# A change to a kernel

A Trainium2 kernel in raw Bass. Each change is traced through the code before it is run; then its result is given, and at the end why.

## The inputs

From the reference program:

~~~python
kernel_name = 'mk_gnn_preln_d4_gnn_r32_5c0426'
~~~

The reference program's inputs, by name, type and shape:

~~~text
x: float32 [3125, 128]
src: int32 [100000]
dst: int32 [100000]
L0_gnn_W: float32 [128, 128]
L0_gnn_b: float32 [128]
L1_gnn_Ws: float32 [3, 128, 128]
L1_gnn_Wd: float32 [3, 128, 128]
L1_gnn_att_s: float32 [3, 4, 32]
L1_gnn_att_d: float32 [3, 4, 32]
L1_gnn_b: float32 [3, 128]
L2_gnn_M_w: float32 [128, 256]
L2_gnn_M_b: float32 [128]
L2_gnn_U_w: float32 [128, 1664]
L2_gnn_U_b: float32 [128]
L2_gnn_bn_gamma: float32 [128]
L2_gnn_bn_beta: float32 [128]
L3_gnn_W1_neigh: float32 [128, 128]
L3_gnn_W1_root: float32 [128, 128]
L3_gnn_b1: float32 [128]
L3_gnn_W2_neigh: float32 [128, 128]
L3_gnn_W2_root: float32 [128, 128]
L3_gnn_b2: float32 [128]
~~~

## The kernel

This version passes the check below. Parts that the changes do not touch are left out, as marked.

~~~python
from contextlib import ExitStack
import concourse.bass as bass
from concourse import mybir
ALU = mybir.AluOpType
ACT = mybir.ActivationFunctionType
F32 = mybir.dt.float32
BF16 = mybir.dt.bfloat16
I32 = mybir.dt.int32
P = 128
D = 128
H = 4
C = D // H
HC = C + 1
GATW = H * HC
BIG = 1.5e38
NEG_SLOPE, GAT_EPS = 0.2, 1e-16
LN_EPS, BN_EPS, STD_EPS, PNA_DELTA = 1e-5, 1e-5, 1e-30, 2.5
MEAN0, GAT, PNA, MEAN1, MEAN2 = "mean0", "gat", "pna", "mean1", "mean2"
KINDS = [MEAN0, GAT, GAT, GAT, PNA, MEAN1, MEAN2]
GAT_FIRST, PNA_PASS, OUT_PASS = 1, 4, 6
NORMED = [0, 1, 4, 5]
SLOTS = 4
ROWS_SLOTS = 2
class Pass:
    def __init__(self, number, kind, lane, before):
        self.number, self.kind = number, kind
        self.steps = 7 if kind == PNA else 14
        self.groups = lane // self.steps
        self.rounds = self.groups // SLOTS
        self.table_w = H * HC + 2 * H if kind == GAT else D
        self.step_w = {PNA: 3 * D, GAT: self.table_w}.get(kind, D)
        self.gather_at = D if kind == PNA else 0
        self.state_w = {PNA: 4 * D, GAT: GATW + H}.get(kind, D)
        self.ops = 1 if kind in (MEAN0, MEAN1, MEAN2) else 2
        self.updates = self.groups * self.steps * self.ops
        b = before
        self.gathers0 = b.gathers0 + b.rounds * b.steps * 16 if b else 0
        self.groups0 = b.groups0 + b.groups if b else 0
        self.steps0 = (b.steps0 + b.updates if b else 0) + 1
        self.rows0 = b.rows0 + b.groups // ROWS_SLOTS * 16 if b else 0
        self.small0 = b.small0 + (12 * b.groups if b.kind == GAT else 0) if b else 0
        self.exps0 = b.exps0 + (b.groups if b.kind == GAT else 0) if b else 0
    def gathered(self, rnd):
        return self.gathers0 + self.steps * 16 + rnd * (self.steps * 16)
    def updated(self, rnd, s):
        n = self.steps * self.ops
        return rnd * (SLOTS * n) + (self.steps0 + (s + 1) * n)
def build(nc, x, src, dst, W0, b0, Ws, Wd, att_s, att_d, gat_b, M_w, M_b, U_w, U_b, gamma, beta,
          W1n, W1r, b1, W2n, W2r, b2, out):
    N, E = x.shape[0], src.shape[0]
    NT = 25
    NP = N // NT
    NN = P * NT
    LANE = 784
    EP = P * LANE
    LAST_LANE = E - (P - 1) * LANE
    HI = NN // P
    assert N == NP * NT and NP <= P and 0 < LAST_LANE <= LANE and LANE % (14 * SLOTS) == 0
    passes = []
    for n, kind in enumerate(KINDS):
        passes.append(Pass(n, kind, LANE, passes[-1] if passes else None))
    GMAX = max(SLOTS * p.steps * p.step_w for p in passes)
    RMAX = max(ROWS_SLOTS * p.steps * p.state_w for p in passes)
    TW = max(p.table_w for p in passes)
    with ExitStack() as ctx:
        def sb(name, shape, dt=F32):
            return ctx.enter_context(nc.sbuf_tensor(name, shape, dt))
        def ps(name, shape):
            return ctx.enter_context(nc.psum_tensor(name, shape, F32))
        def sem(name):
            return ctx.enter_context(nc.semaphore(name))
        table_d = {w: nc.dram_tensor(f"table{w}", (NN, w), F32).ap() for w in {p.table_w for p in passes}}
        rows_d = {w: nc.dram_tensor(f"rows{w}", (EP, w), F32).ap() for w in {p.state_w for p in passes}}
        start_ad_d = nc.dram_tensor("start_ad", (EP + NN, H), F32).ap()
        degree_d = nc.dram_tensor("degree", (NN,), F32).ap()
        start_d = nc.dram_tensor("start", (NN,), F32).ap()
        last_d = nc.dram_tensor("last", (NN,), F32).ap()
        xt = sb("xt", [P, NT, D])
        hT = sb("hT", [P, NT, P])
        root = sb("root", [P, NT, D])
        ring = sb("ring", [P, GMAX + RMAX])
        side = sb("side", [P, max(LANE * H, NT * (GATW + H))])
        pick = sb("pick", [P, NN])
        src_i = sb("src_i", [P, LANE], I32)
        dst_i = sb("dst_i", [P, LANE], I32)
        lo_hi = sb("lo_hi", [P, 2, LANE])
        keep = sb("keep", [P, 2, LANE])
        fresh = sb("fresh", [P, LANE])
        src_win = sb("src_win", [P, SLOTS, 14], I32)
        keep_win = sb("keep_win", [P, SLOTS, 2, 14])
        onehot = sb("onehot", [P, 2, 14, P + HI], BF16)
        iota_lo = sb("iota_lo", [P, P])
        zeros_b = sb("zeros_b", [P, P], BF16)
        ident = sb("ident", [P, P])
        ones = sb("ones", [P, P])
        before = sb("before", [P, P])
        lane_last = sb("lane_last", [P, 2])
        node_id = sb("node_id", [P, NT])
        same = sb("same", [P, 2, P])
        dlast = sb("dlast", [P, 2, P])
        dfirst_i = sb("dfirst_i", [P, 1], I32)
        hist = sb("hist", [HI, P])
        deg = sb("deg", [P, NT])
# ... lines 104 to 106 left out
        has = sb("has", [P, NT])
# ... lines 108 to 110 left out
        amp = sb("amp", [P, NT])
# ... lines 112 to 128 left out
        lane_x = sb("lane_x", [P, 4, P])
        lane_s = sb("lane_s", [P, 4, P])
        lane_e = sb("lane_e", [P, 2, P])
        Z = sb("Z", [P, 4 * D])
        sm = sb("sm", [P, 3, NT, 2 * H])
        rden = sb("rden", [P, NT, H])
        aggT = sb("aggT", [P, 2, 4 * P])
        bn = sb("bn", [P, 3, D])
        psT = [ps(f"psT{i}", [P, 512]) for i in range(2)]
        psY = [ps(f"psY{i}", [P, 512]) for i in range(2)]
        psL = ps("psL", [P, 512])
        psZ = ps("psZ", [P, 512])
        psH = ps("psH", [P, 512])
        psS = ps("psS", [P, 512])
# ... lines 143 to 145 left out
        w_d = flat[:, 16 * D:19 * D].rearrange("p (l d) -> p l d", d=D)
        att_sb = flat[:, 19 * D:25 * D].rearrange("p (a l d) -> p a l d", l=3, d=D)
        part_i = ring[:, 0:LANE].bitcast(I32)
        def gathered_rows(p, s):
            n = p.steps * p.step_w
            return ring[:, s * n:(s + 1) * n].rearrange("p (k w) -> p k w", w=p.step_w)
        def state_rows(p, r):
            n = p.steps * p.state_w
            return ring[:, GMAX + r * n:GMAX + (r + 1) * n].rearrange("p (k w) -> p k w", w=p.state_w)
        def ytab(p):
            return ring[:, 0:NT * p.table_w].rearrange("p (t w) -> p t w", w=p.table_w)
        u = ring[:, NT * TW:NT * (TW + D)].rearrange("p (t w) -> p t w", w=D)
        bc_start = ring[:, 3400:3400 + NN]
        bc_last = ring[:, 3400 + NN:3400 + 2 * NN]
        assert 3400 + 2 * NN <= GMAX
        def ends(p):
            return ring[:, 0:NT * p.state_w].rearrange("p (t w) -> p t w", w=p.state_w)
        def pick_t(t):
            return pick[:].rearrange("q (p t) -> q t p", t=NT)[:, t, :]
        ad_lane = side[:, 0:LANE * H].rearrange("p (j h) -> p j h", h=H)
# ... lines 166 to 168 left out
        src_in, dst_in, x_in = sem("src_in"), sem("dst_in"), sem("x_in")
        w_in = sem("w_in")
        zero_in = sem("zero_in")
        const_rdy = sem("const_rdy")
# ... lines 173 to 181 left out
        y_ps, y_rdy = sem("y_ps"), sem("y_rdy")
        table_out = sem("table_out")
        ad_scattered = sem("ad_scattered")
        ad_in, ad_first_in = sem("ad_in"), sem("ad_first_in")
        gathered = [sem(f"gathered{s}") for s in range(SLOTS)]
        gate = sem("gate")
        src_rdy, keep_rdy = sem("src_rdy"), sem("keep_rdy")
        updated = sem("updated")
        small = sem("small")
        exp_in, exp_rdy = sem("exp_in"), sem("exp_rdy")
        sq_rdy = sem("sq_rdy")
        rows_out = [sem(f"rows_out{r}") for r in range(ROWS_SLOTS)]
        onehot_rdy, counted = sem("onehot_rdy"), sem("counted")
# ... lines 195 to 228 left out
        def _(sp):
# ... lines 230 to 233 left out
            sp.wait_ge(cleared, 2)
            sp.dma_start(src_i[0:P - 1, :], src[0:(P - 1) * LANE].rearrange("(p j) -> p j", j=LANE)).then_inc(src_in, 16)
            sp.dma_start(src_i[P - 1:P, 0:LAST_LANE],
                         src[(P - 1) * LANE:E].rearrange("(a j) -> a j", a=1)).then_inc(src_in, 16)
            sp.wait_ge(cleared, 3)
            sp.dma_start(xt[0:NP, :, :], x.rearrange("(p t) d -> p t d", t=NT)).then_inc(x_in, 16)
            for to, frm in loads:
                sp.dma_start(to, frm).then_inc(w_in, 16)
            sp.wait_ge(cleared, 4)
            sp.dma_start(start_ad_d[0:EP, :].rearrange("(p j) h -> p (j h)", p=P),
                         side[:, 0:LANE * H]).then_inc(zero_in, 16)
            for p in passes:
                sp.wait_ge(y_rdy, 2 * NT * (p.number + 1))
                sp.dma_start(table_d[p.table_w].rearrange("(p t) w -> p t w", t=NT), ytab(p)).then_inc(table_out, 16)
                if p.kind == GAT:
                    sp.wait_ge(ad_scattered, 16 * NT * (p.number - GAT_FIRST + 1))
                    sp.dma_start(ad_lane, start_ad_d[0:EP, :].rearrange("(p j) h -> p j h", p=P)).then_inc(ad_in, 16)
                lanes = rows_d[p.state_w].rearrange("(p j) w -> p j w", j=LANE)
                def store(rnd):
                    for s in range(SLOTS):
                        sp.wait_ge(updated, p.updated(rnd, s))
                        sp.dma_start(lanes[:, bass.ds(rnd * (SLOTS * p.steps) + s * p.steps, p.steps), :],
                                     state_rows(p, s % ROWS_SLOTS)).then_inc(rows_out[s % ROWS_SLOTS], 16)
                with sp.Fori(0, p.rounds, 1) as rnd:
                    store(rnd)
                if p.number == 0:
                    sp.wait_ge(hist_rdy, 1)
                    sp.dma_start(degree_d.rearrange("(a b) -> a b", b=P), hist[:]).then_inc(hist_out, 16)
                    sp.wait_ge(hist_out, 16)
# ... lines 263 to 266 left out
                    sp.wait_ge(seg_out, 32)
                    sp.dma_start(bc_start, start_d.partition_broadcast(P)).then_inc(seg_in, 16)
                    sp.dma_start(bc_last, last_d.partition_broadcast(P)).then_inc(seg_in, 16)
            sp.wait_ge(done, 1)
            sp.dma_start(out.rearrange("(p t) d -> p t d", t=NT), xt[0:NP, :, :]).then_inc(stored, 16)
# ... lines 272 to 277 left out
        def _(pool):
# ... lines 279 to 291 left out
            for p in passes:
                g = p.number - GAT_FIRST
                if p.kind == GAT:
# ... lines 295 to 298 left out
                    for t in range(NT):
                        pool.indirect_dma_start(out=start_ad_d, out_offset=bass.IndirectOffsetOnAxis(
                            ap=start_i[:, t:t + 1], axis=0), in_=ytab(p)[:, t, GATW + H:GATW + 2 * H],
                            in_offset=None).then_inc(ad_scattered, 16)
                pool.wait_ge(table_out, 16 * (p.number + 1))
                table = table_d[p.table_w]
                if p.kind == GAT:
                    pool.indirect_dma_start(out=ad_first[:, 0:p.table_w], out_offset=None, in_=table,
                                            in_offset=bass.IndirectOffsetOnAxis(ap=dfirst_i[:, 0:1], axis=0)
                                            ).then_inc(ad_first_in, 16)
                    pool.wait_ge(ad_scattered, 16 * NT * (g + 1))
                def gather(rnd):
                    for s in range(SLOTS):
                        pool.wait_ge(src_rdy, rnd * SLOTS + (p.groups0 + s + 1))
                        if type(rnd) is not int:
                            pool.sem_inc(gate, 1)
                        if type(rnd) is not int or rnd > 0:
                            pool.wait_ge(updated, p.updated(rnd - 1, s))
                            if type(rnd) is not int:
                                pool.sem_inc(gate, 1)
                        rows = gathered_rows(p, s)
                        for k in range(p.steps):
                            pool.indirect_dma_start(
                                out=rows[:, k, p.gather_at:p.gather_at + p.table_w], out_offset=None, in_=table,
                                in_offset=bass.IndirectOffsetOnAxis(ap=src_win[:, s, k:k + 1], axis=0)
                            ).then_inc(gathered[s], 16)
                gather(0)
                with pool.Fori(1, p.rounds, 1) as rnd:
                    gather(rnd)
                pool.wait_ge(index_rdy, 2)
                for r in range(ROWS_SLOTS):
                    pool.wait_ge(rows_out[r], p.rows0 + p.groups // ROWS_SLOTS * 16)
                pool.wait_ge(laneT_ps, p.number + 1)
                for t in range(NT):
                    pool.indirect_dma_start(out=ends(p)[:, t, :], out_offset=None, in_=rows_d[p.state_w],
# ... lines 334 to 336 left out
        def _(act):
# ... lines 338 to 340 left out
            for p in passes:
                if p.number in NORMED:
                    norm += 1
                    act.wait_ge(var_rdy, norm)
                    nc.scalar.activation(rstd[:], mv[:, :, 1], ACT.Sqrt, bias=eps[:, 0:1]).then_inc(std_rdy, 1)
                for b in range(7):
                    k = min(4, NT - 4 * b)
                    act.wait_ge(hT_ps, 7 * p.number + b + 1)
                    nc.scalar.activation(hT[:, 4 * b:4 * b + k, :],
                                         psT[b % 2][:, 0:k * P].rearrange("f (t n) -> f t n", n=P),
                                         ACT.Relu).then_inc(hT_rdy, 1)
                def window(rnd, s):
                    at = bass.ds(rnd * (SLOTS * p.steps) + s * p.steps, p.steps)
                    z = s % SLOTS
                    nc.scalar.copy(src_win[:, z, 0:p.steps], src_i[:, at]).then_inc(src_rdy, 1)
                    nc.scalar.copy(keep_win[:, z, :, 0:p.steps], keep[:, :, at]).then_inc(keep_rdy, 1)
                def group(rnd, s, final):
                    if not (final and s >= SLOTS - 2):
                        if type(rnd) is not int or rnd > 0 or s >= 2:
                            act.wait_ge(gathered[(s - 2) % SLOTS], p.gathered(rnd if s >= 2 else rnd - 1))
                            act.wait_ge(updated, p.updated(rnd, s - 2))
                        window(rnd, s + 2)
                    if p.kind == GAT:
                        act.wait_ge(small, rnd * (12 * SLOTS) + (p.small0 + 12 * s + 9))
                        nc.scalar.activation(cw_b[:], d_b[:], ACT.Exp).then_inc(exp_rdy, 1)
                    if p.kind == PNA:
                        rows = gathered_rows(p, s)
                        act.wait_ge(gathered[s], p.gathered(rnd))
                        nc.scalar.activation(rows[:, :, 0:D], rows[:, :, D:2 * D], ACT.Square).then_inc(sq_rdy, 1)
                        nc.scalar.mul(rows[:, :, 2 * D:3 * D], rows[:, :, D:2 * D], -1.0).then_inc(sq_rdy, 1)
                if p.number:
                    act.wait_ge(updated, p.steps0 - 1)
                window(0, 0)
                window(0, 1)
                for s in range(SLOTS):
                    group(0, s, False)
                with act.Fori(1, p.rounds - 1, 1) as rnd:
                    for s in range(SLOTS):
# ... lines 379 to 381 left out
                if p.number == 0:
                    act.wait_ge(ln_in, 1)
                    nc.scalar.activation(amp[:], deg[:], ACT.Ln, bias=1.0).then_inc(ln_rdy, 1)
                if p.kind == GAT:
                    g = p.number - GAT_FIRST
# ... lines 387 to 402 left out
        def _(pe):
            pe.wait_ge(const_rdy, 5)
            pe.wait_ge(w_in, 16 * len(loads))
            for b in range(4):
                if b >= 2:
                    pe.wait_ge(wT_rdy, b - 1)
                for k in range(4):
                    ins = nc.tensor.transpose(psT[b % 2][:, k * P:(k + 1) * P], w_raw[:, 4 * b + k, :], ident[:])
                ins.then_inc(wT_ps, 1)
            pe.wait_ge(dl_rdy, 1)
            nc.tensor.transpose(psL[:, 0:P], dlast[:, 0, :], ident[:]).then_inc(dl_ps, 1)
            pe.wait_ge(wT_rdy, 4)
            for p in passes:
                g = p.number - GAT_FIRST
                pe.wait_ge(u_rdy, p.number + 1)
                for b in range(7):
                    if b >= 2:
                        pe.wait_ge(hT_rdy, 7 * p.number + b - 1)
                    for t in range(4 * b, min(4 * b + 4, NT)):
                        ins = nc.tensor.transpose(psT[b % 2][:, (t % 4) * P:(t % 4 + 1) * P], u[:, t, :], ident[:])
# ... lines 423 to 425 left out
                for t in range(NT):
                    pe.wait_ge(hT_rdy, 7 * p.number + t // 4 + 1)
                    if t >= 2:
                        pe.wait_ge(y_rdy, 2 * NT * p.number + 2 * (t - 1))
                    nc.tensor.matmul(psY[t % 2][:, 0:w.shape[1]], hT[:, t, :], w, start=True, stop=True).then_inc(y_ps, 1)
                if p.number == 0:
                    pe.wait_ge(cleared, 5)
                    nc.tensor.matmul(psH[0:HI, 0:P], zeros_b[:, 0:HI], zeros_b[:], start=True, stop=False,
                                     skip_group_check=True)
                    def count(rnd):
                        for s in range(SLOTS):
                            pe.wait_ge(onehot_rdy, rnd * (2 * SLOTS) + 2 * (s + 1))
                            for k in range(p.steps):
                                ins = nc.tensor.matmul(psH[0:HI, 0:P], onehot[:, s % 2, k, P:P + HI],
                                                       onehot[:, s % 2, k, 0:P], start=False, stop=False,
                                                       skip_group_check=True)
                            ins.then_inc(counted, 1)
                    with pe.Fori(0, p.rounds, 1) as rnd:
                        count(rnd)
                    nc.tensor.matmul(psH[0:HI, 0:P], zeros_b[:, 0:HI], zeros_b[:], start=False, stop=True,
                                     skip_group_check=True).then_inc(counted, 1)
                    pe.wait_ge(sums_rdy, 1)
                    nc.tensor.matmul(psS[:, 0:1], before[:], tmp[:, 0, NT - 1:NT], start=True, stop=True).then_inc(base_ps, 1)
                    pe.wait_ge(pick_rdy, 1)
                    for t in range(NT):
                        ins = nc.tensor.matmul(psS[:, 32 + t:33 + t], pick_t(t), ones[:, 0:1], start=True, stop=True)
                    ins.then_inc(cross_ps, 1)
                parts = {GAT: 3, PNA: 4}.get(p.kind, 1)
                if p.kind == GAT:
                    pe.wait_ge(laneL_rdy, 3 * (g + 1))
                else:
                    pe.wait_ge(updated, p.updated(p.rounds - 1, SLOTS - 1))
# ... lines 458 to 503 left out
        def _(dve):
            v = nc.vector
            chain = [0]
            def link(ins):
                chain[0] += 1
                ins.then_inc(dve_chain, 1)
                dve.wait_ge(dve_chain, chain[0])
            def over_heads(a, n):
                return a.unsqueeze(len(a.shape)).broadcast_to(list(a.shape) + [n])
            def over_feats(a):
                return a.unsqueeze(2).broadcast_to([P, NT, D])
            def over_tiles(a):
                return a.unsqueeze(1).broadcast_to([P, NT, D])
# ... lines 517 to 548 left out
                for n in range(3):
                    link(v.reduce_sum(w_att[:, n, D + H * k:D + H * (k + 1)],
                                      att_sb[:, k, n, :].rearrange("p (h c) -> p h c", h=H), mybir.AxisListType.X))
            dve.wait_ge(x_in, 16)
            norm = 0
            for p in passes:
                g = p.number - GAT_FIRST
                if p.number in NORMED:
# ... lines 557 to 569 left out
                y = ytab(p)
                if p.kind == GAT:
                    link(v.memset(y[:, :, C:GATW:HC], 1.0))
                for t in range(NT):
                    dve.wait_ge(y_ps, NT * p.number + t + 1)
                    pt = psY[t % 2]
                    if p.kind == GAT:
                        v.tensor_copy(y[:, t, 0:GATW].rearrange("p (h c) -> p h c", h=H)[:, :, 0:C],
                                      pt[:, 0:D].rearrange("p (h c) -> p h c", h=H)).then_inc(y_rdy, 1)
                        v.tensor_copy(y[:, t, GATW:GATW + 2 * H], pt[:, D:D + 2 * H]).then_inc(y_rdy, 1)
                    elif p.kind == MEAN0:
                        v.tensor_copy(y[:, t, :], pt[:, 0:D]).then_inc(y_rdy, 1)
                        v.tensor_copy(root[:, t, :], pt[:, 0:D]).then_inc(y_rdy, 1)
                    else:
                        bias = {PNA: BM, MEAN1: B1, MEAN2: B2}[p.kind]
                        v.tensor_copy(y[:, t, :], pt[:, 0:D]).then_inc(y_rdy, 1)
                        v.tensor_tensor(root[:, t, :], pt[:, D:2 * D], rowb[:, bias, :], ALU.add).then_inc(y_rdy, 1)
                if p.kind == GAT:
                    dve.wait_ge(ad_in, 16 * (g + 1))
                    link(v.tensor_tensor(ad_lane, ad_lane, over_heads(fresh[:], H), ALU.mult))
                    dve.wait_ge(ad_first_in, 16 * (g + 1))
# ... lines 591 to 595 left out
                if p.number:
                    for r in range(ROWS_SLOTS):
                        dve.wait_ge(rows_out[r], p.rows0)
                dve.wait_ge(table_out, 16 * (p.number + 1))
                v.memset(state_rows(p, 1)[:, p.steps - 1, :], 0.0).then_inc(updated, 1)
                def group(rnd, s):
                    rows, r = gathered_rows(p, s), s % ROWS_SLOTS
                    state = state_rows(p, r)
                    prev = [state_rows(p, 1 - r)[:, p.steps - 1, :]] + [state[:, k, :] for k in range(p.steps - 1)]
                    n0 = p.steps0 + s * p.steps * p.ops
                    at = rnd * (SLOTS * p.steps * p.ops)
                    if p.number == 0:
                        if type(rnd) is not int or rnd > 0 or s >= 2:
                            dve.wait_ge(counted, rnd * SLOTS + (s - 1))
                        for c, (a, n) in enumerate(((0, P), (P, HI))):
                            digit = lo_hi[:, c, bass.ds(rnd * (SLOTS * p.steps) + s * p.steps, p.steps)]
# ... lines 612 to 621 left out
                        def after(n):
                            dve.wait_ge(small, sat + (s0 + n))
# ... lines 624 to 653 left out
                    elif p.kind == PNA:
                        dve.wait_ge(sq_rdy, rnd * (2 * SLOTS) + 2 * (s + 1))
                        for k in range(p.steps):
                            dve.wait_ge(updated, at + (n0 + 2 * k - (1 if s or k or type(rnd) is not int or rnd else 0)))
                            v.scalar_tensor_tensor(state[:, k, 0:2 * D], prev[k][:, 0:2 * D], kw[:, 0, k:k + 1],
                                                   rows[:, k, 0:2 * D], ALU.mult, ALU.add).then_inc(updated, 1)
                            dve.wait_ge(updated, at + (n0 + 2 * k))
                            v.scalar_tensor_tensor(state[:, k, 2 * D:4 * D], prev[k][:, 2 * D:4 * D], kw[:, 1, k:k + 1],
                                                   rows[:, k, D:3 * D], ALU.min, ALU.max).then_inc(updated, 1)
                    else:
                        for k in range(p.steps):
                            dve.wait_ge(updated, at + (n0 + k))
                            v.scalar_tensor_tensor(state[:, k, :], prev[k], kw[:, 0, k:k + 1], rows[:, k, :],
                                                   ALU.mult, ALU.add).then_inc(updated, 1)
                for s in range(SLOTS):
                    group(0, s)
                with dve.Fori(1, p.rounds, 1) as rnd:
                    for s in range(SLOTS):
                        group(rnd, s)
                dve.wait_ge(updated, p.updated(p.rounds - 1, SLOTS - 1))
                if p.number == 0:
                    dve.wait_ge(counted, p.groups + 1)
                    v.tensor_copy(hist[:], psH[0:HI, 0:P]).then_inc(hist_rdy, 1)
                    dve.wait_ge(deg_in, 16)
                    v.tensor_copy(tmp[:, 3, :], deg[:]).then_inc(ln_in, 1)
# ... lines 679 to 681 left out
                    link(v.tensor_scalar(last[:], tmp[:, 0, :], psS[:, 0:1], None, ALU.add))
                    v.tensor_tensor(start[:], last[:], deg[:], ALU.subtract).then_inc(seg_rdy, 1)
                    dve.wait_ge(seg_rdy, 1)
                    v.tensor_scalar(last[:], last[:], -1.0, None, ALU.add).then_inc(seg_rdy, 1)
# ... lines 686 to 696 left out
                    link(v.reciprocal(tmp[:, 2, :], tmp[:, 2, :]))
                    link(v.tensor_tensor(hrec[:], tmp[:, 2, :], has[:], ALU.mult))
                    dve.wait_ge(ln_rdy, 1)
                    link(v.tensor_scalar(att[:], amp[:], 1e-30, None, ALU.add))
                    link(v.reciprocal(att[:], att[:]))
                    link(v.tensor_scalar(att[:], att[:], PNA_DELTA, None, ALU.mult))
                    link(v.tensor_scalar(amp[:], amp[:], 1.0 / PNA_DELTA, None, ALU.mult))
                    dve.wait_ge(seg_in, 32)
                    link(v.tensor_scalar(pick[:], bc_start, lane_last[:, 0:1], None, ALU.is_le))
                    link(v.scalar_tensor_tensor(pick[:], bc_last, lane_last[:, 0:1], pick[:], ALU.is_gt, ALU.mult))
                    v.scalar_tensor_tensor(pick[:], bc_last, lane_last[:, 1:2], pick[:], ALU.is_le, ALU.mult).then_inc(pick_rdy, 1)
                    dve.wait_ge(cross_ps, 1)
                    link(v.tensor_scalar(cbias[:], psS[:, 32:32 + NT], -1.0, BIG, ALU.add, ALU.mult))
# ... lines 710 to 829 left out
_INS = ["x", "src", "dst", "L0_gnn_W", "L0_gnn_b", "L1_gnn_Ws", "L1_gnn_Wd", "L1_gnn_att_s", "L1_gnn_att_d", "L1_gnn_b",
        "L2_gnn_M_w", "L2_gnn_M_b", "L2_gnn_U_w", "L2_gnn_U_b", "L2_gnn_bn_gamma", "L2_gnn_bn_beta",
        "L3_gnn_W1_neigh", "L3_gnn_W1_root", "L3_gnn_b1", "L3_gnn_W2_neigh", "L3_gnn_W2_root", "L3_gnn_b2"]
def kernel(**inputs):
# ... lines 834 to 839 left out
    for name in _INS:
        a = _np.ascontiguousarray(inputs[name])
        arrays[f"in_{name}_dram"] = a
        args.append(nc.dram_tensor(f"in_{name}_dram", a.shape, _mybir.dt.from_np(a.dtype), kind="ExternalInput").ap())
    x = inputs["x"]
    args.append(nc.dram_tensor("out_0_dram", tuple(x.shape), _mybir.dt.float32, kind="ExternalOutput").ap())
# ... lines 846 to 849 left out
~~~

## The check

Each version is built for the chip and then run in the instruction-level simulator with its race detector on. The run must end, and the outputs must be finite and agree with the reference within bounds. A version can fail by a data race, a semaphore race, a deadlock, NaN or inf, wrong values, a read of memory that it has not written, or a refusal by the build. The simulator fills memory that was never written with NaN and refuses most reads of bytes that still belong to an earlier tile.

## Change 1, to the kernel above

~~~diff
--- before.py
+++ after.py
@@ -5,6 +5,7 @@
 ACT = mybir.ActivationFunctionType
 F32 = mybir.dt.float32
 BF16 = mybir.dt.bfloat16
+F16 = mybir.dt.float16
 I32 = mybir.dt.int32
 P = 128
 D = 128
@@ -25,6 +26,8 @@
     def __init__(self, number, kind, lane, before):
         self.number, self.kind = number, kind
         self.steps = 7 if kind == PNA else 14
+        self.by_pe = self.steps // 7
+        self.by_dma = self.steps - self.by_pe
         self.groups = lane // self.steps
         self.rounds = self.groups // SLOTS
         self.table_w = H * HC + 2 * H if kind == GAT else D
@@ -34,14 +37,15 @@
         self.ops = 1 if kind in (MEAN0, MEAN1, MEAN2) else 2
         self.updates = self.groups * self.steps * self.ops
         b = before
-        self.gathers0 = b.gathers0 + b.rounds * b.steps * 16 if b else 0
+        self.gathers0 = b.gathers0 + b.rounds * b.by_dma * 16 if b else 0
         self.groups0 = b.groups0 + b.groups if b else 0
         self.steps0 = (b.steps0 + b.updates if b else 0) + 1
         self.rows0 = b.rows0 + b.groups // ROWS_SLOTS * 16 if b else 0
+        self.src_bc0 = b.src_bc0 + b.groups // 2 * 16 if b else 0
         self.small0 = b.small0 + (12 * b.groups if b.kind == GAT else 0) if b else 0
         self.exps0 = b.exps0 + (b.groups if b.kind == GAT else 0) if b else 0
     def gathered(self, rnd):
-        return self.gathers0 + self.steps * 16 + rnd * (self.steps * 16)
+        return self.gathers0 + self.by_dma * 16 + rnd * (self.by_dma * 16)
     def updated(self, rnd, s):
         n = self.steps * self.ops
         return rnd * (SLOTS * n) + (self.steps0 + (s + 1) * n)
@@ -51,6 +55,7 @@
     NT = 25
     NP = N // NT
     NN = P * NT
+    MID = N // 2
     LANE = 784
     EP = P * LANE
     LAST_LANE = E - (P - 1) * LANE
@@ -72,6 +77,7 @@
         table_d = {w: nc.dram_tensor(f"table{w}", (NN, w), F32).ap() for w in {p.table_w for p in passes}}
         rows_d = {w: nc.dram_tensor(f"rows{w}", (EP, w), F32).ap() for w in {p.state_w for p in passes}}
         start_ad_d = nc.dram_tensor("start_ad", (EP + NN, H), F32).ap()
+        pe_src_d = nc.dram_tensor("pe_src_d", (2, 2 * LANE // 14 * P), F16).ap()
         degree_d = nc.dram_tensor("degree", (NN,), F32).ap()
         start_d = nc.dram_tensor("start", (NN,), F32).ap()
         last_d = nc.dram_tensor("last", (NN,), F32).ap()
@@ -83,12 +89,10 @@
         pick = sb("pick", [P, NN])
         src_i = sb("src_i", [P, LANE], I32)
         dst_i = sb("dst_i", [P, LANE], I32)
-        lo_hi = sb("lo_hi", [P, 2, LANE])
         keep = sb("keep", [P, 2, LANE])
         fresh = sb("fresh", [P, LANE])
         src_win = sb("src_win", [P, SLOTS, 14], I32)
         keep_win = sb("keep_win", [P, SLOTS, 2, 14])
-        onehot = sb("onehot", [P, 2, 14, P + HI], BF16)
         iota_lo = sb("iota_lo", [P, P])
         zeros_b = sb("zeros_b", [P, P], BF16)
         ident = sb("ident", [P, P])
@@ -97,7 +101,6 @@
         lane_last = sb("lane_last", [P, 2])
         node_id = sb("node_id", [P, NT])
         same = sb("same", [P, 2, P])
-        dlast = sb("dlast", [P, 2, P])
         dfirst_i = sb("dfirst_i", [P, 1], I32)
         hist = sb("hist", [HI, P])
         deg = sb("deg", [P, NT])
@@ -132,8 +135,10 @@
         Z = sb("Z", [P, 4 * D])
         sm = sb("sm", [P, 3, NT, 2 * H])
         rden = sb("rden", [P, NT, H])
-        aggT = sb("aggT", [P, 2, 4 * P])
         bn = sb("bn", [P, 3, D])
+        table_s = sb("table_s", [P, NT, 3, TW], BF16)
+        src_bc = sb("src_bc", [P, 2, 2 * P], F16)
+        node_c = sb("node_c", [P, NT])
         psT = [ps(f"psT{i}", [P, 512]) for i in range(2)]
         psY = [ps(f"psY{i}", [P, 512]) for i in range(2)]
         psL = ps("psL", [P, 512])
@@ -146,6 +151,13 @@
         w_d = flat[:, 16 * D:19 * D].rearrange("p (l d) -> p l d", d=D)
         att_sb = flat[:, 19 * D:25 * D].rearrange("p (a l d) -> p a l d", l=3, d=D)
         part_i = ring[:, 0:LANE].bitcast(I32)
+        lo_hi = pick[:, 0:2 * LANE].rearrange("p (a j) -> p a j", a=2)
+        onehot = side[:].bitcast(BF16)[:, 0:2 * 14 * (P + HI)].rearrange("p (a k w) -> p a k w", a=2, k=14)
+        dlast = lane_s[:, 0:2, :]
+        pe_src = Z[0:2 * LANE // 14, 0:P].bitcast(F16).rearrange("k (v p) -> k v p", p=P)
+        def is_src_of(p):
+            at = side[:, 0:NT * P] if p.kind == PNA else hT[:].rearrange("f t n -> f (t n)")
+            return at.bitcast(BF16).rearrange("p (t e) -> p t e", t=NT)
         def gathered_rows(p, s):
             n = p.steps * p.step_w
             return ring[:, s * n:(s + 1) * n].rearrange("p (k w) -> p k w", w=p.step_w)
@@ -158,6 +170,9 @@
         bc_start = ring[:, 3400:3400 + NN]
         bc_last = ring[:, 3400 + NN:3400 + 2 * NN]
         assert 3400 + 2 * NN <= GMAX
+        aggT = ring[:, NT * 4 * D:NT * 4 * D + 8 * P].rearrange("p (a w) -> p a w", a=2)
+        rest = ring[:, NT * (TW + D):NT * (2 * TW + D)].rearrange("p (t w) -> p t w", w=TW)
+        assert NT * (2 * TW + D) <= GMAX and NT * 4 * D + 8 * P <= GMAX + RMAX
         def ends(p):
             return ring[:, 0:NT * p.state_w].rearrange("p (t w) -> p t w", w=p.state_w)
         def pick_t(t):
@@ -185,6 +200,12 @@
         ad_in, ad_first_in = sem("ad_in"), sem("ad_first_in")
         gathered = [sem(f"gathered{s}") for s in range(SLOTS)]
         gate = sem("gate")
+        pe_src_ps, pe_src_rdy, pe_src_out = sem("pe_src_ps"), sem("pe_src_rdy"), sem("pe_src_out")
+        pe_cols = sem("pe_cols")
+        src_bc_in = [sem(f"src_bc_in{z}") for z in range(2)]
+        is_src_rdy = sem("is_src_rdy")
+        fetched, fetched_rdy = sem("fetched"), sem("fetched_rdy")
+        hi_rdy, rest_rdy, mid_rdy, split_rdy = sem("hi_rdy"), sem("rest_rdy"), sem("mid_rdy"), sem("split_rdy")
         src_rdy, keep_rdy = sem("src_rdy"), sem("keep_rdy")
         updated = sem("updated")
         small = sem("small")
@@ -242,6 +263,9 @@
             sp.wait_ge(cleared, 4)
             sp.dma_start(start_ad_d[0:EP, :].rearrange("(p j) h -> p (j h)", p=P),
                          side[:, 0:LANE * H]).then_inc(zero_in, 16)
+            sp.wait_ge(pe_src_rdy, 2)
+            sp.dma_start(pe_src_d.rearrange("v (k p) -> k v p", p=P), pe_src).then_inc(pe_src_out, 16)
+            sp.wait_ge(pe_src_out, 16)
             for p in passes:
                 sp.wait_ge(y_rdy, 2 * NT * (p.number + 1))
                 sp.dma_start(table_d[p.table_w].rearrange("(p t) w -> p t w", t=NT), ytab(p)).then_inc(table_out, 16)
@@ -249,13 +273,25 @@
                     sp.wait_ge(ad_scattered, 16 * NT * (p.number - GAT_FIRST + 1))
                     sp.dma_start(ad_lane, start_ad_d[0:EP, :].rearrange("(p j) h -> p j h", p=P)).then_inc(ad_in, 16)
                 lanes = rows_d[p.state_w].rearrange("(p j) w -> p j w", j=LANE)
-                def store(rnd):
+                def broadcast(rnd, s):
+                    n = p.by_pe * P
+                    sp.dma_start(src_bc[:, s % 2, 0:n], pe_src_d[1 if p.kind == PNA else 0, bass.ds(
+                        rnd * (SLOTS * n) + s * n, n)].partition_broadcast(P)).then_inc(src_bc_in[s % 2], 16)
+                if p.number:
+                    sp.wait_ge(is_src_rdy, NT * p.groups0)
+                broadcast(0, 0)
+                broadcast(0, 1)
+                def store(rnd, final=False):
                     for s in range(SLOTS):
+                        if not (final and s >= SLOTS - 2):
+                            sp.wait_ge(is_src_rdy, rnd * (NT * SLOTS) + NT * (p.groups0 + s + 1))
+                            broadcast(rnd, s + 2)
                         sp.wait_ge(updated, p.updated(rnd, s))
                         sp.dma_start(lanes[:, bass.ds(rnd * (SLOTS * p.steps) + s * p.steps, p.steps), :],
                                      state_rows(p, s % ROWS_SLOTS)).then_inc(rows_out[s % ROWS_SLOTS], 16)
-                with sp.Fori(0, p.rounds, 1) as rnd:
+                with sp.Fori(0, p.rounds - 1, 1) as rnd:
                     store(rnd)
+                store(p.rounds - 1, final=True)
                 if p.number == 0:
                     sp.wait_ge(hist_rdy, 1)
                     sp.dma_start(degree_d.rearrange("(a b) -> a b", b=P), hist[:]).then_inc(hist_out, 16)
@@ -307,6 +343,7 @@
                                             in_offset=bass.IndirectOffsetOnAxis(ap=dfirst_i[:, 0:1], axis=0)
                                             ).then_inc(ad_first_in, 16)
                     pool.wait_ge(ad_scattered, 16 * NT * (g + 1))
+                pool.wait_ge(split_rdy, 5 * (p.number + 1))
                 def gather(rnd):
                     for s in range(SLOTS):
                         pool.wait_ge(src_rdy, rnd * SLOTS + (p.groups0 + s + 1))
@@ -317,7 +354,7 @@
                             if type(rnd) is not int:
                                 pool.sem_inc(gate, 1)
                         rows = gathered_rows(p, s)
-                        for k in range(p.steps):
+                        for k in range(p.by_dma):
                             pool.indirect_dma_start(
                                 out=rows[:, k, p.gather_at:p.gather_at + p.table_w], out_offset=None, in_=table,
                                 in_offset=bass.IndirectOffsetOnAxis(ap=src_win[:, s, k:k + 1], axis=0)
@@ -349,11 +386,31 @@
                     nc.scalar.activation(hT[:, 4 * b:4 * b + k, :],
                                          psT[b % 2][:, 0:k * P].rearrange("f (t n) -> f t n", n=P),
                                          ACT.Relu).then_inc(hT_rdy, 1)
+                for b in range(6):
+                    w = p.table_w
+                    if b < 5:
+                        act.wait_ge(y_rdy, 2 * NT * p.number + 10 * (b + 1))
+                        nc.scalar.copy(table_s[:, 5 * b:5 * b + 5, 0, 0:w], ytab(p)[:, 5 * b:5 * b + 5, :]).then_inc(hi_rdy, 1)
+                    if b >= 1:
+                        act.wait_ge(rest_rdy, 5 * p.number + b)
+                        nc.scalar.copy(table_s[:, 5 * b - 5:5 * b, 1, 0:w], rest[:, 5 * b - 5:5 * b, 0:w]).then_inc(mid_rdy, 1)
                 def window(rnd, s):
                     at = bass.ds(rnd * (SLOTS * p.steps) + s * p.steps, p.steps)
                     z = s % SLOTS
                     nc.scalar.copy(src_win[:, z, 0:p.steps], src_i[:, at]).then_inc(src_rdy, 1)
                     nc.scalar.copy(keep_win[:, z, :, 0:p.steps], keep[:, :, at]).then_inc(keep_rdy, 1)
+                def fetch(rnd, s, final=False):
+                    if final and s == SLOTS:
+                        return
+                    act.wait_ge(fetched, rnd * SLOTS + (p.groups0 + s + 1))
+                    z = s % SLOTS
+                    if type(rnd) is not int or rnd > 0 or s >= SLOTS:
+                        act.wait_ge(updated, p.updated(rnd - 1, s))
+                    rows = gathered_rows(p, z)
+                    for k in range(p.by_pe):
+                        ins = nc.scalar.copy(rows[:, p.by_dma + k, p.gather_at:p.gather_at + p.table_w],
+                                             psY[k][:, 0:p.table_w])
+                    ins.then_inc(fetched_rdy, 1)
                 def group(rnd, s, final):
                     if not (final and s >= SLOTS - 2):
                         if type(rnd) is not int or rnd > 0 or s >= 2:
@@ -363,15 +420,22 @@
                     if p.kind == GAT:
                         act.wait_ge(small, rnd * (12 * SLOTS) + (p.small0 + 12 * s + 9))
                         nc.scalar.activation(cw_b[:], d_b[:], ACT.Exp).then_inc(exp_rdy, 1)
-                    if p.kind == PNA:
+                        fetch(rnd, s + 1, final)
+                    elif p.kind == PNA:
                         rows = gathered_rows(p, s)
                         act.wait_ge(gathered[s], p.gathered(rnd))
                         nc.scalar.activation(rows[:, :, 0:D], rows[:, :, D:2 * D], ACT.Square).then_inc(sq_rdy, 1)
                         nc.scalar.mul(rows[:, :, 2 * D:3 * D], rows[:, :, D:2 * D], -1.0).then_inc(sq_rdy, 1)
+                        fetch(rnd, s + 1, final)
+                    else:
+                        fetch(rnd, s + 1, final)
                 if p.number:
                     act.wait_ge(updated, p.steps0 - 1)
                 window(0, 0)
                 window(0, 1)
+                act.wait_ge(split_rdy, 5 * (p.number + 1))
+                act.wait_ge(table_out, 16 * (p.number + 1))
+                fetch(0, 0)
                 for s in range(SLOTS):
                     group(0, s, False)
                 with act.Fori(1, p.rounds - 1, 1) as rnd:
@@ -411,6 +475,10 @@
                 ins.then_inc(wT_ps, 1)
             pe.wait_ge(dl_rdy, 1)
             nc.tensor.transpose(psL[:, 0:P], dlast[:, 0, :], ident[:]).then_inc(dl_ps, 1)
+            for c in range(2):
+                pe.wait_ge(pe_cols, c + 1)
+                nc.tensor.transpose(psS[0:2 * LANE // 14, c * P:(c + 1) * P], lane_x[:, c, 0:2 * LANE // 14],
+                                    ident[:]).then_inc(pe_src_ps, 1)
             pe.wait_ge(wT_rdy, 4)
             for p in passes:
                 g = p.number - GAT_FIRST
@@ -428,20 +496,39 @@
                     if t >= 2:
                         pe.wait_ge(y_rdy, 2 * NT * p.number + 2 * (t - 1))
                     nc.tensor.matmul(psY[t % 2][:, 0:w.shape[1]], hT[:, t, :], w, start=True, stop=True).then_inc(y_ps, 1)
+                def fetch(rnd):
+                    for s in range(SLOTS):
+                        for k in range(p.by_pe):
+                            if type(rnd) is not int or rnd > 0 or s > 0:
+                                if k == 0:
+                                    pe.wait_ge(fetched_rdy, rnd * SLOTS + (p.groups0 + s))
+                            for t in range(NT):
+                                if k == 0:
+                                    pe.wait_ge(is_src_rdy, rnd * (NT * SLOTS) + (NT * (p.groups0 + s) + t + 1))
+                                for c in range(3):
+                                    ins = nc.tensor.matmul(psY[k][:, 0:p.table_w], is_src_of(p)[:, t, k * P:(k + 1) * P],
+                                                           table_s[:, t, c, 0:p.table_w],
+                                                           start=(t == 0 and c == 0), stop=(t == NT - 1 and c == 2))
+                        ins.then_inc(fetched, 1)
+                        if p.number == 0:
+                            count(rnd, s)
+                pe.wait_ge(y_rdy, 2 * NT * (p.number + 1))
+                pe.wait_ge(split_rdy, 5 * (p.number + 1))
                 if p.number == 0:
                     pe.wait_ge(cleared, 5)
                     nc.tensor.matmul(psH[0:HI, 0:P], zeros_b[:, 0:HI], zeros_b[:], start=True, stop=False,
                                      skip_group_check=True)
-                    def count(rnd):
-                        for s in range(SLOTS):
-                            pe.wait_ge(onehot_rdy, rnd * (2 * SLOTS) + 2 * (s + 1))
-                            for k in range(p.steps):
-                                ins = nc.tensor.matmul(psH[0:HI, 0:P], onehot[:, s % 2, k, P:P + HI],
-                                                       onehot[:, s % 2, k, 0:P], start=False, stop=False,
-                                                       skip_group_check=True)
-                            ins.then_inc(counted, 1)
-                    with pe.Fori(0, p.rounds, 1) as rnd:
-                        count(rnd)
+                    def count(rnd, s):
+                        pe.wait_ge(onehot_rdy, rnd * (2 * SLOTS) + 2 * (s + 1))
+                        for k in range(p.steps):
+                            ins = nc.tensor.matmul(psH[0:HI, 0:P], onehot[:, s % 2, k, P:P + HI],
+                                                   onehot[:, s % 2, k, 0:P], start=False, stop=False,
+                                                   skip_group_check=True)
+                        ins.then_inc(counted, 1)
+                fetch(0)
+                with pe.Fori(1, p.rounds, 1) as rnd:
+                    fetch(rnd)
+                if p.number == 0:
                     nc.tensor.matmul(psH[0:HI, 0:P], zeros_b[:, 0:HI], zeros_b[:], start=False, stop=True,
                                      skip_group_check=True).then_inc(counted, 1)
                     pe.wait_ge(sums_rdy, 1)
@@ -549,7 +636,19 @@
                 for n in range(3):
                     link(v.reduce_sum(w_att[:, n, D + H * k:D + H * (k + 1)],
                                       att_sb[:, k, n, :].rearrange("p (h c) -> p h c", h=H), mybir.AxisListType.X))
+            dve.wait_ge(src_in, 32)
+            dve.wait_ge(const_rdy, 5)
+            link(v.tensor_scalar(node_c[:], node_id[:], -float(MID), None, ALU.add))
+            for c, n in enumerate((14, 7)):
+                m = n // 7
+                cols = src_i[:].rearrange("p (g n) -> p g n", n=n)[:, :, n - m:n]
+                v.tensor_scalar(lane_x[:, c, 0:2 * LANE // 14].rearrange("p (g m) -> p g m", m=m), cols,
+                                -float(MID), None, ALU.add).then_inc(pe_cols, 1)
+            for c in range(2):
+                dve.wait_ge(pe_src_ps, 2)
+                v.tensor_copy(pe_src[:, c, :], psS[0:2 * LANE // 14, c * P:(c + 1) * P]).then_inc(pe_src_rdy, 1)
             dve.wait_ge(x_in, 16)
+            dve.wait_ge(zero_in, 16)
             norm = 0
             for p in passes:
                 g = p.number - GAT_FIRST
@@ -570,6 +669,18 @@
                 y = ytab(p)
                 if p.kind == GAT:
                     link(v.memset(y[:, :, C:GATW:HC], 1.0))
+                w = p.table_w
+                def split(b):
+                    if 1 <= b <= 5:
+                        at = slice(5 * b - 5, 5 * b)
+                        dve.wait_ge(hi_rdy, 5 * p.number + b)
+                        dve.wait_ge(y_rdy, 2 * NT * p.number + 10 * b)
+                        v.tensor_tensor(rest[:, at, 0:w], y[:, at, :], table_s[:, at, 0, 0:w], ALU.subtract).then_inc(rest_rdy, 1)
+                    if b >= 2:
+                        at = slice(5 * b - 10, 5 * b - 5)
+                        dve.wait_ge(mid_rdy, 5 * p.number + b - 1)
+                        v.tensor_tensor(table_s[:, at, 2, 0:w], rest[:, at, 0:w], table_s[:, at, 1, 0:w],
+                                        ALU.subtract).then_inc(split_rdy, 1)
                 for t in range(NT):
                     dve.wait_ge(y_ps, NT * p.number + t + 1)
                     pt = psY[t % 2]
@@ -584,6 +695,10 @@
                         bias = {PNA: BM, MEAN1: B1, MEAN2: B2}[p.kind]
                         v.tensor_copy(y[:, t, :], pt[:, 0:D]).then_inc(y_rdy, 1)
                         v.tensor_tensor(root[:, t, :], pt[:, D:2 * D], rowb[:, bias, :], ALU.add).then_inc(y_rdy, 1)
+                    if t % 5 == 4:
+                        split(t // 5)
+                split(5)
+                split(6)
                 if p.kind == GAT:
                     dve.wait_ge(ad_in, 16 * (g + 1))
                     link(v.tensor_tensor(ad_lane, ad_lane, over_heads(fresh[:], H), ALU.mult))
@@ -598,8 +713,20 @@
                         dve.wait_ge(rows_out[r], p.rows0)
                 dve.wait_ge(table_out, 16 * (p.number + 1))
                 v.memset(state_rows(p, 1)[:, p.steps - 1, :], 0.0).then_inc(updated, 1)
-                def group(rnd, s):
+                def one_hots(rnd, s):
+                    n = p.by_pe * P
+                    if type(rnd) is not int or rnd > 0 or s > 0:
+                        dve.wait_ge(fetched, rnd * SLOTS + (p.groups0 + s))
+                    dve.wait_ge(src_bc_in[s % 2], rnd * 32 + (p.src_bc0 + s // 2 * 16 + 16))
+                    for t in range(NT):
+                        v.tensor_scalar(is_src_of(p)[:, t, 0:n], src_bc[:, s % 2, 0:n], node_c[:, t:t + 1], None,
+                                        ALU.is_equal).then_inc(is_src_rdy, 1)
+                one_hots(0, 0)
+                def group(rnd, s, final=False):
                     rows, r = gathered_rows(p, s), s % ROWS_SLOTS
+                    if not (final and s == SLOTS - 1):
+                        one_hots(rnd, s + 1)
+                    dve.wait_ge(fetched_rdy, rnd * SLOTS + (p.groups0 + s + 1))
                     state = state_rows(p, r)
                     prev = [state_rows(p, 1 - r)[:, p.steps - 1, :]] + [state[:, k, :] for k in range(p.steps - 1)]
                     n0 = p.steps0 + s * p.steps * p.ops
@@ -667,9 +794,11 @@
                                                    ALU.mult, ALU.add).then_inc(updated, 1)
                 for s in range(SLOTS):
                     group(0, s)
-                with dve.Fori(1, p.rounds, 1) as rnd:
+                with dve.Fori(1, p.rounds - 1, 1) as rnd:
                     for s in range(SLOTS):
                         group(rnd, s)
+                for s in range(SLOTS):
+                    group(p.rounds - 1, s, final=True)
                 dve.wait_ge(updated, p.updated(p.rounds - 1, SLOTS - 1))
                 if p.number == 0:
                     dve.wait_ge(counted, p.groups + 1)
@@ -697,6 +826,7 @@
                     link(v.reciprocal(tmp[:, 2, :], tmp[:, 2, :]))
                     link(v.tensor_tensor(hrec[:], tmp[:, 2, :], has[:], ALU.mult))
                     dve.wait_ge(ln_rdy, 1)
+                    link(v.tensor_tensor(amp[:], amp[:], has[:], ALU.mult))
                     link(v.tensor_scalar(att[:], amp[:], 1e-30, None, ALU.add))
                     link(v.reciprocal(att[:], att[:]))
                     link(v.tensor_scalar(att[:], att[:], PNA_DELTA, None, ALU.mult))
~~~

### Trace

1. Hunks in order.
 - Pass: `by_pe` (2, or 1 for PNA), `by_dma` (12 or 6), `src_bc0`; `gathered` counts fall to `by_dma`.
 - Memory: `pe_src_d`, `table_s`, `src_bc`, `node_c` are new; `lo_hi` moves to `pick`, `onehot` to `side`, `dlast` to `lane_s`, `aggT` and `rest` to `ring`, `pe_src` to `Z`, one-hots to `hT` or `side`.
 - Semaphores for source columns, broadcasts, one-hots, fetches and the three-way split are new.
 - SP: stores `pe_src`, broadcasts two groups ahead, peels the last round.
 - Pool: waits `split_rdy` and gathers `by_dma` rows.
 - ACT: splits the table and copies `psY` into the remaining rows (`fetch`).
 - PE: transposes columns into `psS`, runs one-hot matmuls into `psY`, interleaves `count`.
 - DVE: source columns, split, `one_hots`, peeled final round, `amp` times `has`.

2. Are the broadcast indices right? `2 * LANE // 14` is 112. With 14 steps there are 56 groups of 2 columns; with 7 there are 112 groups of 1. `pe_src_d` holds column k at k·128, and group g starts at g·`by_pe`·128, so the last slice ends at 14336 in both cases. `node_c` and the columns both subtract `MID`; N is at most 3200, so the differences stay near 1700, and integers up to 2048 are exact in fp16. The index closes.

3. Can `src_bc` be overwritten early? Broadcasts 0 and 1 fill both halves. Before broadcast s+2, SP waits for `is_src_rdy` at 25·(`groups0`+s+1), which is group s read. DVE waits `rnd * 32 + (src_bc0 + s // 2 * 16 + 16)`: 16, 16, 32, 32 in round 0 on semaphores z = 0, 1, 0, 1; the look-ahead s=4 gives 48 on z=0. Each semaphore has one DMA in flight, and the full 16 means all data landed, as the Trainium skill states under "DMA: Bandwidth & Descriptors".

4. Does the pipeline start without a cycle? DVE writes one-hots 0 (`is_src_rdy` 25). PE fetches group 0 (`fetched` 1). In `group(0, 0)` DVE passes `fetched` ≥ 1, writes one-hots 1, then waits `fetched_rdy` ≥ 1. ACT has done `window(0, 0)` and `window(0, 1)`, and `fetch(0, 0)` gives it. In pass 0 PE's `count(0, 0)` needs `onehot_rdy` from DVE's group 0, which is now free. ACT's `fetch(0, 1)` needs `fetched` 2, for which PE has one-hots 1. In a middle round the same lag repeats; in the last, `final and s == SLOTS` skips ACT's fetch, and DVE skips its look-ahead at s=3. Counts agree.

5. Is PSUM safe? PE rewrites `psY[0]` and `psY[1]` only after `fetched_rdy` for the previous group, counted once per group on the last copy. At the next pass, `psY` is written without a direct wait, but PE first waits `updated` or `laneL_rdy`, and DVE's last group waited for the last `fetched_rdy`. In `psS`, both transposes are awaited by `pe_src_ps` ≥ 2 before DVE reads. Closed.

6. Do moved buffers overlap something live? `rest` spans words 6700 to 10200, below GMAX 10752 (PNA's 4·7·384); `u` ends at 6700. Pool and ACT wait `split_rdy` at 5·(number+1) before writing gathered rows. `aggT` spans 12800 to 13824, within 17920. `onehot` needs 4284 bf16, or 2142 words of `side`, and `dve.wait_ge(zero_in, 16)` orders it after the zero store. One-hots in `hT` start after every `y_ps`, so the y matmuls are done; PNA uses `side`, 3200 of 3400 words. Uses of `lane_s` and `Z` inside the left-out lines cannot be followed.

7. SBUF growth: `table_s` 21000, `src_bc` 1024, `node_c` 100 bytes; removed 6272 + 8568 + 1024 + 4096 = 19960. Net about 2.2 KiB, with several buffers left out; no total can be formed.

8. Is the split ordered? ACT's `hi` copy waits `y_rdy`; DVE's `rest` waits `hi_rdy` and also its own `y_rdy`; ACT's `mid` waits `rest_rdy`; DVE's third part waits `mid_rdy`, which follows `rest_rdy`. Here the DVE read of `y`, DVE's own writes, gets a wait on its own semaphore, as `link` does elsewhere. Closed.

9. Who orders the fetched row for its readers? DVE waits `fetched_rdy`, so GAT and MEAN rows are covered. PNA has another reader. ACT writes `rows[:, p.by_dma + k, p.gather_at:...]`, which is step 6, columns 128 to 256, with `ins.then_inc(fetched_rdy, 1)`. ACT then runs `nc.scalar.activation(rows[:, :, 0:D], rows[:, :, D:2 * D], ACT.Square)`, which covers all 7 steps, row 6 included, and `nc.scalar.mul` reads the same columns. Is there an ACT wait between?

10. First trip: `fetch(0, 0)` copies row 6 of slot 0; `group(0, 0)` issues the two copies of `window(0, 2)`, waits `gathered[0]`, then squares. `gathered[0]` now counts only the six DMA rows, 96 per group, and says nothing of the copy. Before the change row 6 was a DMA row and that wait covered it. Middle trip: `fetch(rnd, s + 1)` ends one group, and the next waits `gathered` and `updated` for group s−1, neither of which follows the new copy. No ACT wait names `fetched_rdy`; in these branches DVE and PE wait on it, and neither feeds back to ACT before the Square.

11. Does ACT's queue order suffice? The queue is strict FIFO, which fixes issue. On VectorE, the Trainium skill measures a same-engine read after write as unsafe without a semaphore, and under "VectorE: DVE Perf Modes" it reports a ScalarE accumulator output read stale as the next operation's scale. The two window copies lie between on ACT, so stale values are less likely in time, but no semaphore orders the write before the read. Step 9's pair therefore stays open, while the writes of Square and mul reach DVE through `sq_rdy`.

12. Remaining: could padded table rows carry NaN into one-hot sums? The matmuls read every row, and `amp` times `has` is added where padded rows could misbehave; the clearing lines are left out. No printed line shows a NaN.

13. Weighing: indices, counts, PSUM and slot reuse close. The one open access is the PNA Square and mul on a row that ACT itself has just copied, without a wait on `fetched_rdy`; it occurs in every PNA group. The forecast is a data race in pass 4, with some doubt over whether ACT's own program order is taken as ordering.

Verdict before the run: it fails with a data race (chance of passing: 36 in 100).

### Result

The version failed with a data race.

~~~text
RaceCondition: Single-core race (core 0)
READ(ring) without proper synchronization with prior op WRITE(ring) which is Activation instruction #1164, but this READ is only synchronized with Activation instructions through #1160.
Prior Instruction I-4829 : ACT TensorCopy wait:S[fetched]>=225 out=[dt.float32@ring_set+2432:[[17920, 128], [1, 128]]] in=[dt.float32@psY0_set:[[512, 128], [1, 128]]]  update:S[fetched_rdy]++1
Current Instruction I-4833 : ACT Activation wait:S[gathered0]>=10848 out=[dt.float32@ring_set:[[17920, 128], [384, 7], [1, 128]]] in=[dt.float32@ring_set+128:[[17920, 128], [384, 7], [1, 128]], 0, 1, 0] func=ActivationFunctionType.Square  update:S[sq_rdy]++1
~~~

## Trying a fix

Steps 9 and 10 found this. I-4829 is `fetch(0, 0)` writing PNA row 6 (`ring` offset 2432 = 6 · 384 + 128); I-4833 is the Square, waiting only for `gathered0` ≥ 10848. A wait on `fetched_rdy` before Square covers `nc.scalar.mul` too.

~~~diff
--- before.py
+++ after.py
@@ -425,4 +425,5 @@
                         rows = gathered_rows(p, s)
                         act.wait_ge(gathered[s], p.gathered(rnd))
+                        act.wait_ge(fetched_rdy, rnd * SLOTS + (p.groups0 + s + 1))
                         nc.scalar.activation(rows[:, :, 0:D], rows[:, :, D:2 * D], ACT.Square).then_inc(sq_rdy, 1)
                         nc.scalar.mul(rows[:, :, 2 * D:3 * D], rows[:, :, D:2 * D], -1.0).then_inc(sq_rdy, 1)
~~~

The copy for group s brings `fetched_rdy` to `rnd * SLOTS + groups0 + s + 1`, 225 for the first PNA group, so Square and mul now follow it. That copy is always issued earlier on ACT, hence no deadlock, and DVE already waits for the same count. No memory is added. The remaining risk is a fault hidden in later PNA rounds, the reuse of `ring` for `aggT` after them, or passes 5 and 6. Chance of passing: 85 in 100.

The patched version passed the check.

The run confirms that the added wait cures the fault: the same check passes, though the patched version was not run on a chip. The count is exactly that of the group's own copy, so no unneeded order is added. The rest of the change is kept. That the copy is issued before the Square in the later rounds too rests on calls of `group` that are left out; the passing run ended without a deadlock. The one wait also covers `nc.scalar.mul`, and the printed code shows no second place to mend.

## Why change 1 failed

The rule that decides the case is the checker's: ACT issue order does not count as completion, so a read of what ACT itself wrote needs a wait that is ordered after that write's completion, or an explicit drain. The message gives it, by counting ACT as synchronized only through an instruction earlier than the copy. Before the change row 6 came by DMA, and the `gathered` wait covered it. The Trainium skill measures stale same-engine reads between consecutive VectorE operations and for a ScalarE accumulator output; for this plain copy, with window copies mostly between, chip harm is unclear and not run.

The trace in hindsight. The forecast before the first run was right, and steps 9 and 10 decided it. Step 11's "The two window copies lie between on ACT" is too wide: with `final` true and s of 2 or 3, `group` skips `window`, so the copy is followed directly by the Square; the calls that pass it as true are left out. Step 13's doubt, whether program order counts, is settled for the checker: it does not. The sums in steps 3 and 6 recount correctly, and so do the column counts of step 2; its "near 1700" does not follow from N being at most 3200, though source ids below N stay within 1600 of `MID`, which fp16 holds exactly. In step 7 the parts are right, but the net is 22124 − 19960 = 2164 bytes, about 2.1 KiB and not 2.2.

To carry over. When a change moves some rows of a tile from DMA to a copy on an engine, check that every consumer of those rows, one on that same engine included, has a wait that is ordered after the copy or, on that same engine, an explicit drain between, because the old DMA count no longer covers those rows.
